# A change to a kernel

A Trainium2 kernel in Tile for eight cores. Each change is traced through the code before it is run; then its result is given, and at the end why.

## The inputs

From the reference program:

~~~python
kernel_name = 'mk_seq_preln_d1_jaxref_r8_76c04f'
_drawn_inputs = setup_float32
def setup_float32(seed: int=0):
    np.random.seed(seed)
    _w = jnp.asarray
    def _L0_attn_setup():
        import jax, jax.numpy as jnp
        import numpy as np
        D_MODEL = 128
        H = 16
        DH = D_MODEL // H
        WIN = 7
        PAD = WIN // 2
        B, L = (2, 512)
        key = jax.random.key(0)
        ks = jax.random.split(key, 12)
        s = lambda k, shape: jax.random.normal(k, shape, dtype=jnp.float32) * 0.02
        return {'x': jax.random.normal(ks[0], (B, L, D_MODEL), dtype=jnp.float32), 'wq': s(ks[1], (D_MODEL, D_MODEL)), 'wk': s(ks[2], (D_MODEL, D_MODEL)), 'wv': s(ks[3], (D_MODEL, D_MODEL)), 'wo': s(ks[4], (D_MODEL, D_MODEL)), 'bo': s(ks[5], (D_MODEL,)), 'cw1': s(ks[6], (H, 32, 1)), 'cb1': s(ks[7], (H, 32)), 'cw2': s(ks[8], (H, 32, 32)), 'cb2': s(ks[9], (H, 32)), 'cw3': s(ks[10], (H, 1, 32)), 'cb3': s(ks[11], (H, 1))}
    _L0_attn_in = _L0_attn_setup()
    def _L0_ffn_setup():
        import jax, jax.numpy as jnp
        import numpy as np
        HIDDEN = 128
        FFN = 512
        NUM_EXPERTS = 8
        TOP_K = 2
        BATCH, SEQ = (2, 256)
        key = jax.random.key(0)
        ks = jax.random.split(key, 6)
        s_h = 1.0 / np.sqrt(HIDDEN)
        s_f = 1.0 / np.sqrt(FFN)
        return {'hidden_states': jax.random.normal(ks[0], (BATCH, SEQ, HIDDEN), jnp.float32), 'gate_w': jax.random.uniform(ks[1], (HIDDEN, NUM_EXPERTS), jnp.float32, -s_h, s_h), 'gate_b': jax.random.uniform(ks[2], (NUM_EXPERTS,), jnp.float32, -s_h, s_h), 'w1': jax.random.uniform(ks[3], (NUM_EXPERTS, HIDDEN, FFN), jnp.float32, -s_h, s_h), 'w3': jax.random.uniform(ks[4], (NUM_EXPERTS, HIDDEN, FFN), jnp.float32, -s_h, s_h), 'w2': jax.random.uniform(ks[5], (NUM_EXPERTS, FFN, HIDDEN), jnp.float32, -s_f, s_f)}
    _L0_ffn_in = _L0_ffn_setup()
    _d = {'L0_attn_x': _L0_attn_in['x'], 'L0_attn_wq': _L0_attn_in['wq'], 'L0_attn_wk': _L0_attn_in['wk'], 'L0_attn_wv': _L0_attn_in['wv'], 'L0_attn_wo': _L0_attn_in['wo'], 'L0_attn_bo': _L0_attn_in['bo'], 'L0_attn_cw1': _L0_attn_in['cw1'], 'L0_attn_cb1': _L0_attn_in['cb1'], 'L0_attn_cw2': _L0_attn_in['cw2'], 'L0_attn_cb2': _L0_attn_in['cb2'], 'L0_attn_cw3': _L0_attn_in['cw3'], 'L0_attn_cb3': _L0_attn_in['cb3'], 'L0_ffn_gate_w': _L0_ffn_in['gate_w'], 'L0_ffn_gate_b': _L0_ffn_in['gate_b'], 'L0_ffn_w1': _L0_ffn_in['w1'], 'L0_ffn_w3': _L0_ffn_in['w3'], 'L0_ffn_w2': _L0_ffn_in['w2']}
    _x0 = _d['L0_attn_x']
    _d['L0_attn_x'] = jax.random.normal(jax.random.fold_in(jax.random.key(0), 1), (4, 1024, 128), dtype=_x0.dtype)
    del _x0
    return _d
def setup_float32(seed=0):
    import zlib
    import numpy as np
    out = dict(_drawn_inputs(seed))
    spreads = {}
    factors = {'L0_attn_wq': 8.0,
     'L0_attn_wk': 8.0,
     'L0_attn_wv': 2.694,
     'L0_attn_cw1': 64.0,
     'L0_attn_cb1': 64.0,
     'L0_attn_cw2': 64.0,
     'L0_attn_cb2': 64.0,
     'L0_attn_cw3': 64.0,
     'L0_ffn_gate_b': 3.245,
     'L0_attn_cb3': 8.0}
    for name, (base, spread) in spreads.items():
        noise = np.random.default_rng([zlib.crc32(name.encode()), seed]).standard_normal(out[name].shape)
        drawn = base * np.exp(spread * noise) if base else spread * noise
        out[name] = jnp.asarray(drawn.astype(out[name].dtype))
    for name, factor in factors.items():
        out[name] = (out[name] * factor).astype(out[name].dtype)
    return out
def setup_inputs():
    return {k: jnp.asarray(v).astype(jnp.bfloat16) for k, v in setup_float32(0).items()}
~~~

## The kernel

This version passes the check below.

~~~python
from concourse import mybir
import concourse.bass as bass
from concourse.ap import AP
from concourse.libnrt import CoreAddress, get_dma_mask_from_physical, logical_to_physical_core_id
F32 = mybir.dt.float32
BF = mybir.dt.bfloat16
U32 = mybir.dt.uint32
ALU = mybir.AluOpType
ACTF = mybir.ActivationFunctionType
AX = mybir.AxisListType
ET = mybir.EngineType
P = 128
D = 128
H = 16
W = 7
T = 512
NE = 8
FF = 512
EPS = 1e-5
def input_shard_spec():
    return {"L0_attn_x": (("core_a", "core_b"), None, None)}
def win(tile_ap, start, n):
    base = tile_ap[:, start:start + n]
    return AP(base.tensor, base.offset, [list(base.ap[0]), [1, W], [1, n]])
def bc(ap, axis, n):
    a = ap.unsqueeze(axis)
    s = list(a.shape)
    s[axis] = n
    return a.to_broadcast(s)
def kernel(tc, ins, outs):
    nc = tc.nc
    out = outs[0]
    I = {k.replace("L0_attn_", "").replace("L0_ffn_", "f_"): v[(slice(None),) * len(v.shape)] for k, v in ins.items()}
    x = I["x"]
    V, S, G, PE, SP = nc.vector, nc.scalar, nc.gpsimd, nc.tensor, nc.sync
    from contextlib import ExitStack
    with ExitStack() as es:
        cst = es.enter_context(tc.sbuf_pool(name="cst", bufs=1))
        wk = es.enter_context(tc.sbuf_pool(name="wk", bufs=2))
        hp = es.enter_context(tc.sbuf_pool(name="hp", bufs=4))
        ps = es.enter_context(tc.tile_pool(name="ps", bufs=4, space=bass.MemoryType.PSUM))
        pm = es.enter_context(tc.tile_pool(name="pm", bufs=2, space=bass.MemoryType.PSUM))
        def sb(shape, dt, name):
            return cst.tile(shape, dt, name=name)
        def psb(shape, dt=F32, name="psg"):
            return ps.tile(shape, dt, name=name, tag="psg")
        half = SP.partition_id() % 2
        halfv = V.partition_id() % 2
        xs = sb([P, 2, 2, D], BF, "xs")
        xr = x[0, bass.ds(half * T, T), :].rearrange("(c p j) d -> c p (j d)", p=P, c=2)
        xh = sb([6, D], BF, "xh")
        wn = sb([P, 4, D], BF, "wn")
        cw2s = sb([P, 4, 32], BF, "cw2s")
        cw1s = sb([P, 4], BF, "cw1s")
        cb1s = sb([P, 4], BF, "cb1s")
        cb2s = sb([P, 4], BF, "cb2s")
        cw3s = sb([P, 4], BF, "cw3s")
        cb3s = sb([1, H], BF, "cb3s")
        bob = sb([P, D], BF, "bob")
        gws = sb([P, NE], BF, "gws")
        gbs = sb([1, NE], BF, "gbs")
        w1s = sb([P, NE, FF], BF, "w1s")
        w3s = sb([P, NE, FF], BF, "w3s")
        w2s = sb([P, NE, 4, D], BF, "w2s")
        for i, k in enumerate(("wq", "wk", "wv")):
            S.dma_start(out=wn[:, i], in_=I[k][:, :])
        for c in range(2):
            SP.dma_start(out=xs[:, c].rearrange("p j d -> p (j d)"), in_=xr[c])
        SP.dma_start(out=xh[:], in_=x[0, 509:515, :])
        with nc.allow_non_contiguous_dma(reason="tiny"):
            SP.dma_start(out=cw1s[:], in_=I["cw1"].rearrange("(t h) j o -> (h j) (t o)", h=4))
            SP.dma_start(out=cb1s[:], in_=I["cb1"].rearrange("(t h) j -> (h j) t", h=4))
            SP.dma_start(out=cw2s[:], in_=I["cw2"].rearrange("(t h) j i -> (h j) t i", h=4))
            SP.dma_start(out=cb2s[:], in_=I["cb2"].rearrange("(t h) j -> (h j) t", h=4))
            SP.dma_start(out=cw3s[:], in_=I["cw3"].rearrange("(t h) o i -> (h i) (t o)", h=4))
        SP.dma_start(out=cb3s[:], in_=I["cb3"].rearrange("h o -> o h"))
        SP.dma_start(out=wn[:, 3], in_=I["wo"][:, :])
        SP.dma_start(out=bob[:], in_=I["bo"].partition_broadcast(P))
        SP.dma_start(out=gws[:], in_=I["f_gate_w"][:, :])
        SP.dma_start(out=gbs[:], in_=I["f_gate_b"].unsqueeze(0))
        for e0, e1 in ((0, 2), (2, 4), (4, 6), (6, 8)):
            SP.dma_start(out=w1s[:, e0:e1], in_=I["f_w1"][e0:e1].rearrange("e d f -> d e f"))
            SP.dma_start(out=w3s[:, e0:e1], in_=I["f_w3"][e0:e1].rearrange("e d f -> d e f"))
            SP.dma_start(out=w2s[:, e0:e1].rearrange("p e c d -> p e (c d)"),
                         in_=I["f_w2"][e0:e1].rearrange("e (p c) d -> p e (c d)", c=4))
        ones = sb([P, P], BF, "ones")
        V.memset(ones[:], 1.0)
        idb = sb([P, P], BF, "idb")
        G.affine_select(out=idb[:], in_=ones[:], pattern=[[-1, P]], compare_op=ALU.is_equal, fill=0.0, base=0, channel_multiplier=1)
        mhalf = sb([P, 5], F32, "mhalf")
        V.memset(mhalf[:], -0.5)
        hmask = sb([6, 2], F32, "hmask")
        V.memset(hmask[:], 1.0)
        G.affine_select(out=hmask[:, 0:1], in_=hmask[:, 0:1], pattern=[[0, 1]], compare_op=ALU.is_ge, fill=0.0, base=-3, channel_multiplier=1)
        G.affine_select(out=hmask[:, 1:2], in_=hmask[:, 1:2], pattern=[[0, 1]], compare_op=ALU.is_ge, fill=0.0, base=2, channel_multiplier=-1)
        posi = sb([P, P], mybir.dt.int32, "posi")
        G.iota(posi[:], pattern=[[1, P]], base=0, channel_multiplier=0)
        pos = sb([P, W], F32, "pos")
        V.tensor_scalar(pos[:], posi[:, 0:W], 1.0 / 6.0, None, ALU.mult)
        bd = sb([P, 4, P], BF, "bd")
        V.memset(bd[:].rearrange("p a b -> p (a b)"), 0.0)
        mv1 = sb([P, 5, 2], F32, "mv1")
        V.memset(mv1[:], 1.0)
        def stats(dst, src, rows=P):
            st = wk.tile([P, 6], F32, name="lnst", bufs=4)
            V.bn_stats(st[:rows], src)
            V.bn_aggr(dst, st[:rows])
        def rstd(mv, n):
            rs = wk.tile([P, n], F32, name="lnrs%d" % n)
            G.tensor_scalar(rs[:], mv[:, :, 1], EPS, None, ALU.add)
            G.tensor_tensor(rs[:], rs[:], mhalf[:, 0:n], ALU.pow)
            return rs
        for c in range(2):
            for j in range(2):
                stats(mv1[:, 2 * c + j], xs[:, c, j])
        stats(mv1[0:6, 4], xh[:], rows=6)
        rs1 = rstd(mv1, 5)
        hB = sb([P, H], BF, "hB")
        G.affine_select(out=hB[:], in_=ones[:, 0:H], pattern=[[-8, H]], compare_op=ALU.is_ge, fill=0.0, base=0, channel_multiplier=1)
        G.affine_select(out=hB[:], in_=hB[:], pattern=[[8, H]], compare_op=ALU.is_ge, fill=0.0, base=7, channel_multiplier=-1)
        m4 = sb([P, 4], BF, "m4")
        G.affine_select(out=m4[:], in_=ones[:, 0:4], pattern=[[-32, 4]], compare_op=ALU.is_ge, fill=0.0, base=0, channel_multiplier=1)
        G.affine_select(out=m4[:], in_=m4[:], pattern=[[32, 4]], compare_op=ALU.is_ge, fill=0.0, base=31, channel_multiplier=-1)
        wT = sb([P, 4, D], BF, "wT")
        pw = psb([P, 4, D], BF)
        for i in range(3):
            PE.transpose(pw[:, i], wn[:, i], idb[:])
        S.copy(wT[:, 0:3], pw[:, 0:3])
        xnT = sb([P, T + 6], BF, "xnT")
        qT = sb([P, T], BF, "qT")
        kT = sb([P, T + 6], BF, "kT")
        vT = sb([P, T + 6], BF, "vT")
        def lnapply(dst, src, mv, rs):
            V.tensor_scalar(dst, src, mv, rs, ALU.subtract, ALU.mult)
        xnh = sb([6, D], BF, "xnh")
        for c in range(2):
            xn = wk.tile([P, 2, D], BF, name="xn1")
            for j in range(2):
                lnapply(xn[:, j], xs[:, c, j], mv1[:, 2 * c + j, 0:1], rs1[:, 2 * c + j:2 * c + j + 1])
            pt = psb([P, 2, P], BF)
            for j in range(2):
                PE.transpose(pt[:, j], xn[:, j], idb[:])
            S.copy(xnT[:, 3 + c * 256:3 + (c + 1) * 256].rearrange("d (p j) -> d j p", j=2), pt[:])
        lnapply(xnh[:], xh[:], mv1[0:6, 4, 0:1], rs1[0:6, 4:5])
        V.tensor_scalar(xnh[:], xnh[:], hmask[:, bass.ds(halfv, 1)], None, ALU.mult)
        pth = psb([P, 6], BF)
        PE.transpose(pth[:], xnh[:], idb[0:6, 0:6])
        V.tensor_copy(xnT[:, 0:3], pth[:, 0:3])
        V.tensor_copy(xnT[:, T + 3:T + 6], pth[:, 3:6])
        for c in range(2):
            o = c * 259
            pk = psb([P, 259])
            PE.matmul(pk[:], lhsT=wT[:, 1], rhs=xnT[:, o:o + 259], start=True, stop=True)
            V.tensor_copy(kT[:, o:o + 259], pk[:])
            pq = psb([P, 256])
            PE.matmul(pq[:], lhsT=wT[:, 0], rhs=xnT[:, 3 + c * 256:3 + (c + 1) * 256], start=True, stop=True)
            S.copy(qT[:, c * 256:(c + 1) * 256], pq[:])
        for h in range(4):
            r = slice(32 * h, 32 * h + 32)
            V.transpose(out=bd[r, :, r], in_=cw2s[r, :, :])
        g1 = sb([P, 4, W], F32, "g1")
        V.tensor_tensor(g1[:], bc(cw1s[:], 2, W), bc(pos[:], 1, 4), ALU.mult)
        V.tensor_tensor(g1[:], g1[:], bc(cb1s[:], 2, W), ALU.add)
        h1c = sb([P, 4, W], BF, "h1c")
        S.activation(h1c[:], g1[:], ACTF.Gelu)
        pc2 = psb([P, 4, W])
        for t in range(4):
            PE.matmul(pc2[:, t], lhsT=bd[:, t], rhs=h1c[:, t], start=True, stop=True)
        g2 = sb([P, 4, W], F32, "g2")
        V.tensor_tensor(g2[:], pc2[:], bc(cb2s[:], 2, W), ALU.add)
        h2c = sb([P, 4, W], F32, "h2c")
        S.activation(h2c[:], g2[:], ACTF.Gelu)
        cw3m = sb([P, 4, 4], BF, "cw3m")
        V.tensor_tensor(cw3m[:], bc(cw3s[:], 2, 4), bc(m4[:], 1, 4), ALU.mult)
        gm = sb([P, W, 4, 4], BF, "gm")
        V.tensor_tensor(gm[:], bc(h2c[:].rearrange("p t w -> p w t"), 3, 4), bc(cw3m[:], 1, W), ALU.mult)
        pc3 = psb([P, W, H])
        PE.matmul(pc3[:], lhsT=ones[:], rhs=gm[:].rearrange("p w t h -> p (w t h)"), start=True, stop=False)
        PE.matmul(pc3[:], lhsT=ones[0:1, :], rhs=bc(cb3s[:], 1, W), start=False, stop=True)
        cmx = sb([P, H], F32, "cmx")
        V.tensor_reduce(cmx[:], pc3[:].rearrange("p w h -> p h w"), AX.X, ALU.max)
        cz = sb([P, W, H], F32, "cz")
        V.tensor_tensor(cz[:], pc3[:], bc(cmx[:], 1, W), ALU.subtract)
        S.activation(cz[:], cz[:], ACTF.Exp)
        csum = sb([P, H], F32, "csum")
        V.tensor_reduce(csum[:], cz[:].rearrange("p w h -> p h w"), AX.X, ALU.add)
        V.reciprocal(csum[:], csum[:])
        conn2 = sb([P, 2, W, H], BF, "conn2")
        V.tensor_tensor(cz[:], cz[:], bc(csum[:], 1, W), ALU.mult)
        V.tensor_copy(conn2[:, 0], cz[:])
        V.tensor_scalar(conn2[:, 1], cz[:], 1e-9, None, ALU.add)
        esel = sb([W * H, W, P], BF, "esel")
        V.memset(esel[:].rearrange("q w d -> q (w d)"), 1.0)
        G.affine_select(out=esel[:].rearrange("q w (h d) -> q w h d", d=8), in_=esel[:].rearrange("q w (h d) -> q w h d", d=8),
                        pattern=[[-16, W], [-1, H], [0, 8]], compare_op=ALU.is_equal, fill=0.0, base=0, channel_multiplier=1)
        xb = sb([P, 2, 2, D], F32, "xb")
        for c in range(2):
            G.tensor_tensor(xb[:, c], xs[:, c], bc(bob[:], 1, 2), ALU.add)
        utri = sb([P, P], BF, "utri")
        G.affine_select(out=utri[:], in_=ones[:], pattern=[[1, P]], compare_op=ALU.is_ge, fill=0.0, base=0, channel_multiplier=-1)
        io8 = sb([P, NE], F32, "io8")
        G.tensor_copy(io8[:], posi[:, 0:NE])
        io1 = sb([P, P], BF, "io1")
        G.tensor_scalar(io1[:], posi[:], 1, None, ALU.add)
        PE.transpose(pw[:, 3], wn[:, 3], idb[:])
        S.copy(wT[:, 3], pw[:, 3])
        fws = []
        for c in range(2):
            prod = wk.tile([P, W, 256], BF, name="prod")
            V.tensor_tensor(prod[:], bc(qT[:, c * 256:(c + 1) * 256], 1, W), win(kT, c * 256, 256), ALU.mult)
            sc = psb([P, 2, W, H])
            for j in range(2):
                for w in range(W):
                    PE.matmul(sc[:, j, w], lhsT=prod[:, w, j * P:(j + 1) * P], rhs=hB[:], start=True, stop=True)
            o = c * 259
            pv = psb([P, 259])
            PE.matmul(pv[:], lhsT=wT[:, 2], rhs=xnT[:, o:o + 259], start=True, stop=True)
            S.copy(vT[:, o:o + 259], pv[:])
            mx = wk.tile([P, 2, H], F32, name="mx")
            V.tensor_reduce(mx[:], sc[:].rearrange("p j w h -> p j h w"), AX.X, ALU.max)
            z = wk.tile([P, 2, W, H], F32, name="z")
            V.tensor_tensor(z[:], sc[:], bc(mx[:], 2, W), ALU.subtract)
            ee = wk.tile([P, 2, W, H], BF, name="ee")
            S.activation(ee[:], z[:], ACTF.Exp, scale=float(8.0 ** -0.5))
            u2 = wk.tile([P, 2, 2, W * H], BF, name="u2")
            V.tensor_tensor(u2[:], bc(ee[:].rearrange("p j w h -> p j (w h)"), 1, 2), bc(conn2[:].rearrange("p k w h -> p k (w h)"), 2, 2), ALU.mult)
            den = wk.tile([P, 2, H], F32, name="den")
            V.tensor_reduce(den[:], u2[:, 1].rearrange("p j (w h) -> p j h w", w=W), AX.X, ALU.add)
            V.reciprocal(den[:], den[:])
            fw = wk.tile([P, 2, W, H], BF, name="fw")
            V.tensor_tensor(fw[:], u2[:, 0].rearrange("p j (w h) -> p j w h", w=W), bc(den[:], 2, W), ALU.mult)
            fws.append(fw)
        every = sb([P, 8, 2, 2, D], BF, "every")
        cc = es.enter_context(tc.collective(replica_groups=[list(range(8))], shared_outs=[every[:]], sems=2))
        of = out.rearrange("b s d -> (b s) d").rearrange("(r c p j) d -> c p r (j d)", p=P, r=8, c=2)
        x2s, xn2s, Gs, Cs = [], [], [], []
        for c in range(2):
            fw = fws[c]
            prod2 = wk.tile([P, W, 256], BF, name="prod2")
            pft = psb([W * H, 2, P], BF)
            for j in range(2):
                PE.transpose(pft[:, j], fw[:, j].rearrange("p w h -> p (w h)"), idb[:])
            fwT = wk.tile([W * H, 256], BF, name="fwT")
            S.copy(fwT[:], pft[:].rearrange("q j p -> q (j p)"))
            for w0, nw in ((0, 2), (2, 2), (4, 2), (6, 1)):
                pf = psb([P, 2, 256])
                for w in range(nw):
                    PE.matmul(pf[:, w], lhsT=esel[:, w0 + w], rhs=fwT[:], start=True, stop=True)
                vw = win(vT, c * 256, 256)[:, w0:w0 + nw]
                V.tensor_tensor(prod2[:, w0:w0 + nw], pf[:, 0:nw], vw, ALU.mult)
            pa = psb([P, 2, D])
            for j in range(2):
                for w in range(W):
                    PE.matmul(pa[:, j], lhsT=prod2[:, w].rearrange("d (p j) -> d j p", j=2)[:, j], rhs=wT[:, 3], start=(w == 0), stop=(w == W - 1))
            x2 = wk.tile([P, 2, D], F32, name="x2")
            V.tensor_tensor(x2[:], pa[:], xb[:, c], ALU.add)
            xn2 = wk.tile([P, 2, D], BF, name="xn2")
            mv2 = wk.tile([P, 2, 2], F32, name="mv2")
            for j in range(2):
                stats(mv2[:, j], x2[:, j])
            rs2 = rstd(mv2, 2)
            for j in range(2):
                lnapply(xn2[:, j], x2[:, j], mv2[:, j, 0:1], rs2[:, j:j + 1])
            pt = psb([P, 2, P], BF)
            for j in range(2):
                PE.transpose(pt[:, j], xn2[:, j], idb[:])
            xn2T = wk.tile([P, 256], BF, name="xn2T")
            S.copy(xn2T[:], pt[:].rearrange("d j p -> d (j p)"))
            pg = psb([P, 2, NE])
            for j in range(2):
                PE.matmul(pg[:, j], lhsT=xn2T[:, j * P:(j + 1) * P], rhs=gws[:], start=True, stop=False)
                PE.matmul(pg[:, j], lhsT=ones[0:1, :], rhs=gbs[:], start=False, stop=True)
            lg = wk.tile([P, 2, NE], F32, name="lg")
            V.tensor_copy(lg[:], pg[:])
            m8 = wk.tile([P, 2, 8], F32, name="m8")
            i8 = wk.tile([P, 2, 8], U32, name="i8")
            for j in range(2):
                V.max(m8[:, j], lg[:, j])
                V.max_index(i8[:, j], m8[:, j], lg[:, j])
            fi = wk.tile([P, 2, 2], F32, name="fi")
            V.tensor_copy(fi[:], i8[:, :, 0:2])
            oh = wk.tile([P, 2, 2, NE], F32, name="oh")
            V.tensor_tensor(oh[:], bc(bc(io8[:], 1, 2), 1, 2), bc(fi[:].rearrange("p j k -> p k j"), 3, NE), ALU.is_equal)
            sel = wk.tile([P, 2, NE], BF, name="sel")
            V.tensor_tensor(sel[:], oh[:, 0], oh[:, 1], ALU.add)
            pp = psb([P, 2, NE])
            PE.matmul(pp[:, 0], lhsT=utri[:], rhs=sel[:, 0], start=True, stop=True)
            PE.matmul(pp[:, 1], lhsT=ones[:], rhs=sel[:, 0], start=True, stop=False)
            PE.matmul(pp[:, 1], lhsT=utri[:], rhs=sel[:, 1], start=False, stop=True)
            pm_ = wk.tile([P, 2, NE], BF, name="posm")
            V.tensor_tensor(pm_[:], pp[:], sel[:], ALU.mult)
            Gt = wk.tile([P, 2, NE, P], BF, name="Gt")
            for j in range(2):
                V.tensor_tensor(Gt[:, j], bc(io1[:], 1, NE), bc(pm_[:, j], 2, P), ALU.is_equal)
            dl = wk.tile([P, 2], F32, name="dl")
            V.tensor_tensor(dl[:], m8[:, :, 0], m8[:, :, 1], ALU.subtract)
            th = wk.tile([P, 2], F32, name="th")
            S.activation(th[:], dl[:], ACTF.Tanh, scale=0.5)
            ww = wk.tile([P, 2, 2], F32, name="ww")
            G.tensor_scalar(ww[:, 0], th[:], 0.5, 0.5, ALU.mult, ALU.add)
            G.tensor_scalar(ww[:, 1], th[:], -0.5, 0.5, ALU.mult, ALU.add)
            G.tensor_tensor(oh[:], oh[:], bc(ww[:], 3, NE), ALU.mult)
            cw = wk.tile([P, 2, NE], BF, name="cw")
            G.tensor_tensor(cw[:], oh[:, 0], oh[:, 1], ALU.add)
            Ct = wk.tile([P, 2, NE, P], BF, name="Ct")
            for j in range(2):
                G.tensor_tensor(Ct[:, j], Gt[:, j], bc(cw[:, j], 2, P), ALU.mult)
            x2s.append(x2); xn2s.append(xn2); Gs.append(Gt); Cs.append(Ct)
        def moe(c):
            xn2, Gt, Ct = xn2s[c], Gs[c], Cs[c]
            xg = wk.tile([P, NE, P], BF, name="xg")
            ysb = wk.tile([P, NE, P], BF, name="ysb")
            CT = wk.tile([P, 2, NE, P], BF, name="CT")
            for q in range(2):
                px = psb([P, 4, P])
                for j in range(2):
                    PE.matmul(px[:], lhsT=xn2[:, j], rhs=Gt[:, j, 4 * q:4 * q + 4], start=(j == 0), stop=(j == 1))
                (S.copy if q == 0 else V.tensor_copy)(xg[:, 4 * q:4 * q + 4], px[:])
            for e in range(NE):
                p1 = pm.tile([P, 4, P], F32, name="p1")
                p3 = pm.tile([P, 4, P], F32, name="p3")
                for f in range(4):
                    PE.matmul(p1[:, f], lhsT=w1s[:, e].rearrange("d (p c) -> d c p", c=4)[:, f], rhs=xg[:, e], start=True, stop=True)
                for f in range(4):
                    PE.matmul(p3[:, f], lhsT=w3s[:, e].rearrange("d (p c) -> d c p", c=4)[:, f], rhs=xg[:, e], start=True, stop=True)
                s1 = hp.tile([P, 4, P], BF, name="s1")
                S.activation(s1[:], p1[:], ACTF.Silu)
                hh = hp.tile([P, 4, P], BF, name="hh")
                V.tensor_tensor(hh[:], s1[:], p3[:], ALU.mult)
                if e % 4 == 0:
                    pys = psb([P, 4, P])
                for f in range(4):
                    PE.matmul(pys[:, e % 4], lhsT=hh[:, f], rhs=w2s[:, e, f], start=(f == 0), stop=(f == 3))
                if e % 4 == 3:
                    (S.copy if e == 3 else V.tensor_copy)(ysb[:, e - 3:e + 1], pys[:])
                if e in (1, 4):
                    j = e // 4
                    pct = psb([P, NE, P], BF)
                    for k in range(NE):
                        PE.transpose(pct[:, k], Ct[:, j, k], idb[:])
                    S.copy(CT[:, j], pct[:])
            yp = psb([P, 2, D])
            for e in range(NE):
                for j in range(2):
                    PE.matmul(yp[:, j], lhsT=CT[:, j, e], rhs=ysb[:, e], start=(e == 0 and j == 0), stop=(e == NE - 1), skip_group_check=True)
            mine = wk.tile([P, 2, D], BF, name="mine")
            V.tensor_tensor(mine[:], yp[:], x2s[c][:], ALU.add)
            return mine
        mines = [moe(0), moe(1)]
        def send(c):
            mine = mines[c]
            for arm in tc.SwitchCoreId([ET.Pool, ET.SP], n=128):
                r = arm.logical % 8
                base = arm.logical - r
                dst = logical_to_physical_core_id(base, 0)
                if r == 0:
                    if c == 0:
                        cc.wait_entry_barrier(synchronizes=[every[:]])
                    G.tensor_copy(every[:, 0, c], mine[:])
                    tot = sum(bin(get_dma_mask_from_physical(logical_to_physical_core_id(base + q, 0), dst)).count("1") for q in range(1, 8))
                    cc.wait_inc(cc.sems[c], tot, acquire=[every[:, :, c]])
                    SP.dma_start(out=of[c], in_=every[:, :, c].rearrange("p r j d -> p r (j d)"))
                else:
                    me = logical_to_physical_core_id(arm.logical, 0)
                    pa_ = CoreAddress.from_physical(dst)
                    cc.remote_dma(every[:, r, c], mine[:], remote_sem=cc.sems[c], pid=pa_.pnc, routing_id=pa_.rid,
                                  dma_engine_mask=get_dma_mask_from_physical(me, dst))
        send(0)
        send(1)
~~~

## The check

Each version is built for the chip and then run in the instruction-level simulator with its race detector on. The run must end, and the outputs must be finite and agree with the reference within bounds. A version can fail by a data race, a semaphore race, a deadlock, NaN or inf, wrong values, a read of memory that it has not written, or a refusal by the build. The simulator fills memory that was never written with NaN and refuses most reads of bytes that still belong to an earlier tile. Tile gives a tile its slot at its first write; tiles of one tag take their slots in the order in which the code first writes them, while other ready work may be reordered; a deadlock over slots is found when the kernel is built. The race detector takes semaphore waits and drains, with what follows from them, as order. Queue order serves between TensorE's matmuls and transposes, except in the row-tile case below; on another engine it does not order a compute instruction's write after an earlier compute instruction's read, whatever the distance. It also counts as data races, when nothing orders them, two engines on one PSUM bank and 32-partition quadrant, reads included; two matmuls from different row tiles of one tiling mode into one bank and quadrant; and two Pool instructions in which different Q7 cores both read or both write the same 16 partitions, the cores being counted from each operand's start partition. A wait on an engine's compute instruction covers its earlier compute instructions. Most reads of SBUF or PSUM bytes last written under another tensor's name are refused, padding included.

## Change 1, to the kernel above

~~~diff
--- before.py
+++ after.py
@@ -38,12 +38,12 @@
         cst = es.enter_context(tc.sbuf_pool(name="cst", bufs=1))
         wk = es.enter_context(tc.sbuf_pool(name="wk", bufs=2))
         hp = es.enter_context(tc.sbuf_pool(name="hp", bufs=4))
-        ps = es.enter_context(tc.tile_pool(name="ps", bufs=4, space=bass.MemoryType.PSUM))
+        ps = es.enter_context(tc.tile_pool(name="ps", bufs=2, space=bass.MemoryType.PSUM))
         pm = es.enter_context(tc.tile_pool(name="pm", bufs=2, space=bass.MemoryType.PSUM))
         def sb(shape, dt, name):
             return cst.tile(shape, dt, name=name)
-        def psb(shape, dt=F32, name="psg"):
-            return ps.tile(shape, dt, name=name, tag="psg")
+        def psb(c, shape, dt=F32):
+            return ps.tile(shape, dt, name="psg%d" % c, tag="psg%d" % c)
         half = SP.partition_id() % 2
         halfv = V.partition_id() % 2
         xs = sb([P, 2, 2, D], BF, "xs")
@@ -62,15 +62,16 @@
         w1s = sb([P, NE, FF], BF, "w1s")
         w3s = sb([P, NE, FF], BF, "w3s")
         w2s = sb([P, NE, 4, D], BF, "w2s")
+        with nc.allow_non_contiguous_dma(reason="tiny"):
+            S.dma_start(out=cw1s[:], in_=I["cw1"].rearrange("(t h) j o -> (h j) (t o)", h=4))
+            S.dma_start(out=cb1s[:], in_=I["cb1"].rearrange("(t h) j -> (h j) t", h=4))
+            S.dma_start(out=cw2s[:], in_=I["cw2"].rearrange("(t h) j i -> (h j) t i", h=4))
         for i, k in enumerate(("wq", "wk", "wv")):
             S.dma_start(out=wn[:, i], in_=I[k][:, :])
         for c in range(2):
             SP.dma_start(out=xs[:, c].rearrange("p j d -> p (j d)"), in_=xr[c])
         SP.dma_start(out=xh[:], in_=x[0, 509:515, :])
         with nc.allow_non_contiguous_dma(reason="tiny"):
-            SP.dma_start(out=cw1s[:], in_=I["cw1"].rearrange("(t h) j o -> (h j) (t o)", h=4))
-            SP.dma_start(out=cb1s[:], in_=I["cb1"].rearrange("(t h) j -> (h j) t", h=4))
-            SP.dma_start(out=cw2s[:], in_=I["cw2"].rearrange("(t h) j i -> (h j) t i", h=4))
             SP.dma_start(out=cb2s[:], in_=I["cb2"].rearrange("(t h) j -> (h j) t", h=4))
             SP.dma_start(out=cw3s[:], in_=I["cw3"].rearrange("(t h) o i -> (h i) (t o)", h=4))
         SP.dma_start(out=cb3s[:], in_=I["cb3"].rearrange("h o -> o h"))
@@ -85,10 +86,20 @@
                          in_=I["f_w2"][e0:e1].rearrange("e (p c) d -> p e (c d)", c=4))
         ones = sb([P, P], BF, "ones")
         V.memset(ones[:], 1.0)
+        esel = sb([W * H, W, P], BF, "esel")
+        V.memset(esel[:].rearrange("q w d -> q (w d)"), 1.0)
         idb = sb([P, P], BF, "idb")
         G.affine_select(out=idb[:], in_=ones[:], pattern=[[-1, P]], compare_op=ALU.is_equal, fill=0.0, base=0, channel_multiplier=1)
         mhalf = sb([P, 5], F32, "mhalf")
         V.memset(mhalf[:], -0.5)
+        G.affine_select(out=esel[:].rearrange("q w (h d) -> q w h d", d=8), in_=esel[:].rearrange("q w (h d) -> q w h d", d=8),
+                        pattern=[[-16, W], [-1, H], [0, 8]], compare_op=ALU.is_equal, fill=0.0, base=0, channel_multiplier=1)
+        hB = sb([P, H], BF, "hB")
+        G.affine_select(out=hB[:], in_=ones[:, 0:H], pattern=[[-8, H]], compare_op=ALU.is_ge, fill=0.0, base=0, channel_multiplier=1)
+        G.affine_select(out=hB[:], in_=hB[:], pattern=[[8, H]], compare_op=ALU.is_ge, fill=0.0, base=7, channel_multiplier=-1)
+        m4 = sb([P, 4], BF, "m4")
+        G.affine_select(out=m4[:], in_=ones[:, 0:4], pattern=[[-32, 4]], compare_op=ALU.is_ge, fill=0.0, base=0, channel_multiplier=1)
+        G.affine_select(out=m4[:], in_=m4[:], pattern=[[32, 4]], compare_op=ALU.is_ge, fill=0.0, base=31, channel_multiplier=-1)
         hmask = sb([6, 2], F32, "hmask")
         V.memset(hmask[:], 1.0)
         G.affine_select(out=hmask[:, 0:1], in_=hmask[:, 0:1], pattern=[[0, 1]], compare_op=ALU.is_ge, fill=0.0, base=-3, channel_multiplier=1)
@@ -107,7 +118,7 @@
             V.bn_aggr(dst, st[:rows])
         def rstd(mv, n):
             rs = wk.tile([P, n], F32, name="lnrs%d" % n)
-            G.tensor_scalar(rs[:], mv[:, :, 1], EPS, None, ALU.add)
+            G.tensor_scalar(rs[:], mv[:, :, 1], EPS, 1.0, ALU.add, ALU.mult)
             G.tensor_tensor(rs[:], rs[:], mhalf[:, 0:n], ALU.pow)
             return rs
         for c in range(2):
@@ -115,46 +126,6 @@
                 stats(mv1[:, 2 * c + j], xs[:, c, j])
         stats(mv1[0:6, 4], xh[:], rows=6)
         rs1 = rstd(mv1, 5)
-        hB = sb([P, H], BF, "hB")
-        G.affine_select(out=hB[:], in_=ones[:, 0:H], pattern=[[-8, H]], compare_op=ALU.is_ge, fill=0.0, base=0, channel_multiplier=1)
-        G.affine_select(out=hB[:], in_=hB[:], pattern=[[8, H]], compare_op=ALU.is_ge, fill=0.0, base=7, channel_multiplier=-1)
-        m4 = sb([P, 4], BF, "m4")
-        G.affine_select(out=m4[:], in_=ones[:, 0:4], pattern=[[-32, 4]], compare_op=ALU.is_ge, fill=0.0, base=0, channel_multiplier=1)
-        G.affine_select(out=m4[:], in_=m4[:], pattern=[[32, 4]], compare_op=ALU.is_ge, fill=0.0, base=31, channel_multiplier=-1)
-        wT = sb([P, 4, D], BF, "wT")
-        pw = psb([P, 4, D], BF)
-        for i in range(3):
-            PE.transpose(pw[:, i], wn[:, i], idb[:])
-        S.copy(wT[:, 0:3], pw[:, 0:3])
-        xnT = sb([P, T + 6], BF, "xnT")
-        qT = sb([P, T], BF, "qT")
-        kT = sb([P, T + 6], BF, "kT")
-        vT = sb([P, T + 6], BF, "vT")
-        def lnapply(dst, src, mv, rs):
-            V.tensor_scalar(dst, src, mv, rs, ALU.subtract, ALU.mult)
-        xnh = sb([6, D], BF, "xnh")
-        for c in range(2):
-            xn = wk.tile([P, 2, D], BF, name="xn1")
-            for j in range(2):
-                lnapply(xn[:, j], xs[:, c, j], mv1[:, 2 * c + j, 0:1], rs1[:, 2 * c + j:2 * c + j + 1])
-            pt = psb([P, 2, P], BF)
-            for j in range(2):
-                PE.transpose(pt[:, j], xn[:, j], idb[:])
-            S.copy(xnT[:, 3 + c * 256:3 + (c + 1) * 256].rearrange("d (p j) -> d j p", j=2), pt[:])
-        lnapply(xnh[:], xh[:], mv1[0:6, 4, 0:1], rs1[0:6, 4:5])
-        V.tensor_scalar(xnh[:], xnh[:], hmask[:, bass.ds(halfv, 1)], None, ALU.mult)
-        pth = psb([P, 6], BF)
-        PE.transpose(pth[:], xnh[:], idb[0:6, 0:6])
-        V.tensor_copy(xnT[:, 0:3], pth[:, 0:3])
-        V.tensor_copy(xnT[:, T + 3:T + 6], pth[:, 3:6])
-        for c in range(2):
-            o = c * 259
-            pk = psb([P, 259])
-            PE.matmul(pk[:], lhsT=wT[:, 1], rhs=xnT[:, o:o + 259], start=True, stop=True)
-            V.tensor_copy(kT[:, o:o + 259], pk[:])
-            pq = psb([P, 256])
-            PE.matmul(pq[:], lhsT=wT[:, 0], rhs=xnT[:, 3 + c * 256:3 + (c + 1) * 256], start=True, stop=True)
-            S.copy(qT[:, c * 256:(c + 1) * 256], pq[:])
         for h in range(4):
             r = slice(32 * h, 32 * h + 32)
             V.transpose(out=bd[r, :, r], in_=cw2s[r, :, :])
@@ -163,18 +134,20 @@
         V.tensor_tensor(g1[:], g1[:], bc(cb1s[:], 2, W), ALU.add)
         h1c = sb([P, 4, W], BF, "h1c")
         S.activation(h1c[:], g1[:], ACTF.Gelu)
-        pc2 = psb([P, 4, W])
+        pc2 = psb(1, [P, 4, W])
         for t in range(4):
             PE.matmul(pc2[:, t], lhsT=bd[:, t], rhs=h1c[:, t], start=True, stop=True)
         g2 = sb([P, 4, W], F32, "g2")
         V.tensor_tensor(g2[:], pc2[:], bc(cb2s[:], 2, W), ALU.add)
         h2c = sb([P, 4, W], F32, "h2c")
         S.activation(h2c[:], g2[:], ACTF.Gelu)
+        warm = sb([P, 1], F32, "warm")
+        S.activation(warm[:], h2c[:, 0, 0:1], ACTF.Exp)
         cw3m = sb([P, 4, 4], BF, "cw3m")
         V.tensor_tensor(cw3m[:], bc(cw3s[:], 2, 4), bc(m4[:], 1, 4), ALU.mult)
         gm = sb([P, W, 4, 4], BF, "gm")
         V.tensor_tensor(gm[:], bc(h2c[:].rearrange("p t w -> p w t"), 3, 4), bc(cw3m[:], 1, W), ALU.mult)
-        pc3 = psb([P, W, H])
+        pc3 = psb(1, [P, W, H])
         PE.matmul(pc3[:], lhsT=ones[:], rhs=gm[:].rearrange("p w t h -> p (w t h)"), start=True, stop=False)
         PE.matmul(pc3[:], lhsT=ones[0:1, :], rhs=bc(cb3s[:], 1, W), start=False, stop=True)
         cmx = sb([P, H], F32, "cmx")
@@ -189,10 +162,40 @@
         V.tensor_tensor(cz[:], cz[:], bc(csum[:], 1, W), ALU.mult)
         V.tensor_copy(conn2[:, 0], cz[:])
         V.tensor_scalar(conn2[:, 1], cz[:], 1e-9, None, ALU.add)
-        esel = sb([W * H, W, P], BF, "esel")
-        V.memset(esel[:].rearrange("q w d -> q (w d)"), 1.0)
-        G.affine_select(out=esel[:].rearrange("q w (h d) -> q w h d", d=8), in_=esel[:].rearrange("q w (h d) -> q w h d", d=8),
-                        pattern=[[-16, W], [-1, H], [0, 8]], compare_op=ALU.is_equal, fill=0.0, base=0, channel_multiplier=1)
+        wT = sb([P, 4, D], BF, "wT")
+        pw = psb(0, [P, 3, D], BF)
+        for i in range(3):
+            PE.transpose(pw[:, i], wn[:, i], idb[:])
+        S.copy(wT[:, 0:3], pw[:, 0:3])
+        xnT = sb([P, T + 6], BF, "xnT")
+        qT = sb([P, T], BF, "qT")
+        kT = sb([P, T + 6], BF, "kT")
+        vT = sb([P, T + 6], BF, "vT")
+        def lnapply(dst, src, mv, rs):
+            V.tensor_scalar(dst, src, mv, rs, ALU.subtract, ALU.mult)
+        xnh = sb([6, D], BF, "xnh")
+        for c in range(2):
+            xn = wk.tile([P, 2, D], BF, name="xn1")
+            for j in range(2):
+                lnapply(xn[:, j], xs[:, c, j], mv1[:, 2 * c + j, 0:1], rs1[:, 2 * c + j:2 * c + j + 1])
+            pt = psb(c, [P, 2, P], BF)
+            for j in range(2):
+                PE.transpose(pt[:, j], xn[:, j], idb[:])
+            S.copy(xnT[:, 3 + c * 256:3 + (c + 1) * 256].rearrange("d (p j) -> d j p", j=2), pt[:])
+        lnapply(xnh[:], xh[:], mv1[0:6, 4, 0:1], rs1[0:6, 4:5])
+        V.tensor_scalar(xnh[:], xnh[:], hmask[:, bass.ds(halfv, 1)], None, ALU.mult)
+        pth = psb(1, [P, 6], BF)
+        PE.transpose(pth[:], xnh[:], idb[0:6, 0:6])
+        V.tensor_copy(xnT[:, 0:3], pth[:, 0:3])
+        V.tensor_copy(xnT[:, T + 3:T + 6], pth[:, 3:6])
+        for c in range(2):
+            o = c * 259
+            pk = psb(c, [P, 259])
+            PE.matmul(pk[:], lhsT=wT[:, 1], rhs=xnT[:, o:o + 259], start=True, stop=True)
+            V.tensor_copy(kT[:, o:o + 259], pk[:])
+            pq = psb(c, [P, 256])
+            PE.matmul(pq[:], lhsT=wT[:, 0], rhs=xnT[:, 3 + c * 256:3 + (c + 1) * 256], start=True, stop=True)
+            S.copy(qT[:, c * 256:(c + 1) * 256], pq[:])
         xb = sb([P, 2, 2, D], F32, "xb")
         for c in range(2):
             G.tensor_tensor(xb[:, c], xs[:, c], bc(bob[:], 1, 2), ALU.add)
@@ -200,20 +203,24 @@
         G.affine_select(out=utri[:], in_=ones[:], pattern=[[1, P]], compare_op=ALU.is_ge, fill=0.0, base=0, channel_multiplier=-1)
         io8 = sb([P, NE], F32, "io8")
         G.tensor_copy(io8[:], posi[:, 0:NE])
-        io1 = sb([P, P], BF, "io1")
-        G.tensor_scalar(io1[:], posi[:], 1, None, ALU.add)
-        PE.transpose(pw[:, 3], wn[:, 3], idb[:])
-        S.copy(wT[:, 3], pw[:, 3])
-        fws = []
+        io1 = sb([P, P, NE], BF, "io1")
+        G.iota(io1[:], pattern=[[1, P], [0, NE]], base=1, channel_multiplier=0, allow_small_or_imprecise_dtypes=True)
+        pwo = psb(1, [P, D], BF)
+        PE.transpose(pwo[:], wn[:, 3], idb[:])
+        S.copy(wT[:, 3], pwo[:])
+        every = sb([P, 8, 2, 2, D], BF, "every")
+        cc = es.enter_context(tc.collective(replica_groups=[list(range(8))], shared_outs=[every[:]], sems=2))
+        of = out.rearrange("b s d -> (b s) d").rearrange("(r c p j) d -> c p r (j d)", p=P, r=8, c=2)
+        x2s, xn2s, Gs, Cs = [], [], [], []
         for c in range(2):
             prod = wk.tile([P, W, 256], BF, name="prod")
             V.tensor_tensor(prod[:], bc(qT[:, c * 256:(c + 1) * 256], 1, W), win(kT, c * 256, 256), ALU.mult)
-            sc = psb([P, 2, W, H])
+            sc = psb(c, [P, 2, W, H])
             for j in range(2):
                 for w in range(W):
                     PE.matmul(sc[:, j, w], lhsT=prod[:, w, j * P:(j + 1) * P], rhs=hB[:], start=True, stop=True)
             o = c * 259
-            pv = psb([P, 259])
+            pv = psb(c, [P, 259])
             PE.matmul(pv[:], lhsT=wT[:, 2], rhs=xnT[:, o:o + 259], start=True, stop=True)
             S.copy(vT[:, o:o + 259], pv[:])
             mx = wk.tile([P, 2, H], F32, name="mx")
@@ -229,26 +236,19 @@
             V.reciprocal(den[:], den[:])
             fw = wk.tile([P, 2, W, H], BF, name="fw")
             V.tensor_tensor(fw[:], u2[:, 0].rearrange("p j (w h) -> p j w h", w=W), bc(den[:], 2, W), ALU.mult)
-            fws.append(fw)
-        every = sb([P, 8, 2, 2, D], BF, "every")
-        cc = es.enter_context(tc.collective(replica_groups=[list(range(8))], shared_outs=[every[:]], sems=2))
-        of = out.rearrange("b s d -> (b s) d").rearrange("(r c p j) d -> c p r (j d)", p=P, r=8, c=2)
-        x2s, xn2s, Gs, Cs = [], [], [], []
-        for c in range(2):
-            fw = fws[c]
             prod2 = wk.tile([P, W, 256], BF, name="prod2")
-            pft = psb([W * H, 2, P], BF)
+            pft = psb(c, [W * H, 2, P], BF)
             for j in range(2):
                 PE.transpose(pft[:, j], fw[:, j].rearrange("p w h -> p (w h)"), idb[:])
             fwT = wk.tile([W * H, 256], BF, name="fwT")
             S.copy(fwT[:], pft[:].rearrange("q j p -> q (j p)"))
             for w0, nw in ((0, 2), (2, 2), (4, 2), (6, 1)):
-                pf = psb([P, 2, 256])
+                pf = psb(c, [P, 2, 256])
                 for w in range(nw):
                     PE.matmul(pf[:, w], lhsT=esel[:, w0 + w], rhs=fwT[:], start=True, stop=True)
                 vw = win(vT, c * 256, 256)[:, w0:w0 + nw]
                 V.tensor_tensor(prod2[:, w0:w0 + nw], pf[:, 0:nw], vw, ALU.mult)
-            pa = psb([P, 2, D])
+            pa = psb(c, [P, 2, D])
             for j in range(2):
                 for w in range(W):
                     PE.matmul(pa[:, j], lhsT=prod2[:, w].rearrange("d (p j) -> d j p", j=2)[:, j], rhs=wT[:, 3], start=(w == 0), stop=(w == W - 1))
@@ -261,12 +261,12 @@
             rs2 = rstd(mv2, 2)
             for j in range(2):
                 lnapply(xn2[:, j], x2[:, j], mv2[:, j, 0:1], rs2[:, j:j + 1])
-            pt = psb([P, 2, P], BF)
+            pt = psb(c, [P, 2, P], BF)
             for j in range(2):
                 PE.transpose(pt[:, j], xn2[:, j], idb[:])
             xn2T = wk.tile([P, 256], BF, name="xn2T")
             S.copy(xn2T[:], pt[:].rearrange("d j p -> d (j p)"))
-            pg = psb([P, 2, NE])
+            pg = psb(c, [P, 2, NE])
             for j in range(2):
                 PE.matmul(pg[:, j], lhsT=xn2T[:, j * P:(j + 1) * P], rhs=gws[:], start=True, stop=False)
                 PE.matmul(pg[:, j], lhsT=ones[0:1, :], rhs=gbs[:], start=False, stop=True)
@@ -283,15 +283,15 @@
             V.tensor_tensor(oh[:], bc(bc(io8[:], 1, 2), 1, 2), bc(fi[:].rearrange("p j k -> p k j"), 3, NE), ALU.is_equal)
             sel = wk.tile([P, 2, NE], BF, name="sel")
             V.tensor_tensor(sel[:], oh[:, 0], oh[:, 1], ALU.add)
-            pp = psb([P, 2, NE])
+            pp = psb(c, [P, 2, NE])
             PE.matmul(pp[:, 0], lhsT=utri[:], rhs=sel[:, 0], start=True, stop=True)
             PE.matmul(pp[:, 1], lhsT=ones[:], rhs=sel[:, 0], start=True, stop=False)
             PE.matmul(pp[:, 1], lhsT=utri[:], rhs=sel[:, 1], start=False, stop=True)
             pm_ = wk.tile([P, 2, NE], BF, name="posm")
             V.tensor_tensor(pm_[:], pp[:], sel[:], ALU.mult)
-            Gt = wk.tile([P, 2, NE, P], BF, name="Gt")
-            for j in range(2):
-                V.tensor_tensor(Gt[:, j], bc(io1[:], 1, NE), bc(pm_[:, j], 2, P), ALU.is_equal)
+            Gt = wk.tile([P, 2, P, NE], BF, name="Gt")
+            for j in range(2):
+                V.tensor_tensor(Gt[:, j], io1[:], bc(pm_[:, j], 1, P), ALU.is_equal)
             dl = wk.tile([P, 2], F32, name="dl")
             V.tensor_tensor(dl[:], m8[:, :, 0], m8[:, :, 1], ALU.subtract)
             th = wk.tile([P, 2], F32, name="th")
@@ -302,9 +302,9 @@
             G.tensor_tensor(oh[:], oh[:], bc(ww[:], 3, NE), ALU.mult)
             cw = wk.tile([P, 2, NE], BF, name="cw")
             G.tensor_tensor(cw[:], oh[:, 0], oh[:, 1], ALU.add)
-            Ct = wk.tile([P, 2, NE, P], BF, name="Ct")
-            for j in range(2):
-                G.tensor_tensor(Ct[:, j], Gt[:, j], bc(cw[:, j], 2, P), ALU.mult)
+            Ct = wk.tile([P, 2, P, NE], BF, name="Ct")
+            for j in range(2):
+                G.tensor_tensor(Ct[:, j], Gt[:, j], bc(cw[:, j], 1, P), ALU.mult)
             x2s.append(x2); xn2s.append(xn2); Gs.append(Gt); Cs.append(Ct)
         def moe(c):
             xn2, Gt, Ct = xn2s[c], Gs[c], Cs[c]
@@ -312,10 +312,10 @@
             ysb = wk.tile([P, NE, P], BF, name="ysb")
             CT = wk.tile([P, 2, NE, P], BF, name="CT")
             for q in range(2):
-                px = psb([P, 4, P])
+                px = psb(c, [P, P // 2, NE])
                 for j in range(2):
-                    PE.matmul(px[:], lhsT=xn2[:, j], rhs=Gt[:, j, 4 * q:4 * q + 4], start=(j == 0), stop=(j == 1))
-                (S.copy if q == 0 else V.tensor_copy)(xg[:, 4 * q:4 * q + 4], px[:])
+                    PE.matmul(px[:], lhsT=xn2[:, j], rhs=Gt[:, j, 64 * q:64 * q + 64], start=(j == 0), stop=(j == 1))
+                (S.copy if q == 0 else V.tensor_copy)(xg[:, :, 64 * q:64 * q + 64], px[:].rearrange("d s e -> d e s"))
             for e in range(NE):
                 p1 = pm.tile([P, 4, P], F32, name="p1")
                 p3 = pm.tile([P, 4, P], F32, name="p3")
@@ -328,18 +328,18 @@
                 hh = hp.tile([P, 4, P], BF, name="hh")
                 V.tensor_tensor(hh[:], s1[:], p3[:], ALU.mult)
                 if e % 4 == 0:
-                    pys = psb([P, 4, P])
+                    pys = psb(c, [P, 4, P])
                 for f in range(4):
                     PE.matmul(pys[:, e % 4], lhsT=hh[:, f], rhs=w2s[:, e, f], start=(f == 0), stop=(f == 3))
                 if e % 4 == 3:
                     (S.copy if e == 3 else V.tensor_copy)(ysb[:, e - 3:e + 1], pys[:])
                 if e in (1, 4):
                     j = e // 4
-                    pct = psb([P, NE, P], BF)
+                    pct = psb(c, [P, NE, P], BF)
                     for k in range(NE):
-                        PE.transpose(pct[:, k], Ct[:, j, k], idb[:])
+                        PE.transpose(pct[:, k], Ct[:, j, :, k], idb[:])
                     S.copy(CT[:, j], pct[:])
-            yp = psb([P, 2, D])
+            yp = psb(c, [P, 2, D])
             for e in range(NE):
                 for j in range(2):
                     PE.matmul(yp[:, j], lhsT=CT[:, j, e], rhs=ysb[:, e], start=(e == 0 and j == 0), stop=(e == NE - 1), skip_group_check=True)
~~~

### Trace

1. Hunks in order.
 - `ps` goes from `bufs=4` to `bufs=2`, and `psb(c, ...)` picks tag `psg0` or `psg1`.
 - The loads of `cw1s`, `cb1s`, `cw2s` move from the SP queue to the ACT queue, ahead of `wn`.
 - `esel`, `hB` and `m4` are built earlier.
 - `rstd` gets a second op, `ALU.mult` by 1.0.
 - The first three transposes of `wn`, the `lnapply` calls of layer norm 1 and the `kT`/`qT` projections move after the connection network. `pc2` and `pc3` take tag `psg1`, and `warm` is new.
 - `pw` shrinks to three blocks; `pwo` holds the fourth. `io1` becomes `[P, P, NE]`, made by `G.iota`.
 - The two `for c in range(2)` loops (attention scores plus `vT`; output projection plus routing) become one loop, and `fws` disappears.
 - `Gt` and `Ct` become `[P, 2, P, NE]`. `px` is `[P, 64, 8]`, `xg` is written through a rearranged view, and the transposes read `Ct[:, j, :, k]`.

2. PSUM space. `ps` has two tags of two buffers. The largest tile is `[P, 4, P]` F32, 2048 bytes, one bank, so 4 banks. `pm` has `p1` and `p3`, two buffers each of 2048 bytes: 4 banks. The sum is 8, and the Trainium skill's PSUM page gives 8 banks per partition. It fits exactly.

3. Can two slots per tag deadlock? In `moe(c)` the first writes under `psg{c}` are px(q=0) in slot A, px(q=1) in B, pys(e=0) in A after the first copy to `xg`, then pct(e=1) in B after the second.
 - pys(e=0) is freed by the copy at e=3, pct(e=1) by `S.copy(CT[:, j], pct[:])`.
 - pys(e=4) takes a slot, then pct(e=4) takes the other. `yp` needs either, and both are freed by copies that do not depend on `yp`.
 - At most two are live together. In the attention loop sc and pv are live together. pft waits for a release by `z` (the last reader of `sc`) or the `vT` copy, and neither reads pft. No cycle appears.

4. The moved loads. `cw2s` is read by `V.transpose(out=bd[r, :, r], in_=cw2s[r, :, :])` after its DMA in code order, and `g1` reads `cw1s` and `cb1s` after theirs. Tile places the semaphores. `cb2s`, `cw3s`, `cb3s` remain loaded above their reads. This closes.

5. The earlier constants. `esel` is memset by VectorE, then selected in place by Pool over partitions 0 to 111. `hB` and `m4` read `ones`, memset earlier. All operands are in SBUF, and each in-place pass starts at partition 0 on both sides, so each Q7 core reads its own partitions. The added `ALU.mult` by 1.0 leaves the value unchanged. `warm` reads `h2c[:, 0, 0:1]`, written just above by the Gelu.

6. `pw` and `wT`. `wT[:, 0:3]` is copied before `kT`/`qT` read blocks 1 and 0. Block 3 is written by `S.copy(wT[:, 3], pwo[:])`, ahead of the loop whose `pa` matmuls read it. `xnT` columns 3 to 514 come from the two copies, 0 to 2 and 515 to 517 from `pth`. `T + 6` = 518, so all are written before `kT` reads them.

7. The merged loop: which columns of `vT` exist when the first trip reads them? The write is
 `S.copy(vT[:, o:o + 259], pv[:])` with `o = c * 259`.
 - Trip c=0 writes columns 0 to 258; trip c=1 writes 259 to 517.
 - The read is `vw = win(vT, c * 256, 256)[:, w0:w0 + nw]`, where `win` has steps `[1, W], [1, n]`. Window row w at c=0 covers columns w to w + 255.
 - w=0: 0 to 255. w=3: 3 to 258, still inside. w=4: 4 to 259. w=5: 5 to 260. w=6: 6 to 261.
 - So the groups (4,2) and (6,1) at c=0 read columns 259, 260 and 261.

8. Does something else write those columns first? `vT = sb([P, T + 6], BF, "vT")` is followed by no memset, and the only write is the copy in the loop. Before the change both copies ran in the first loop, so columns 259 to 261 were filled before any `prod2`. After it, the c=1 copy stands after the c=0 reads in code order.
 - Tile takes its dependencies from the order of the code. The c=0 read followed by the c=1 write is a write after a read, so the copy waits for the product. No schedule can place it ahead.

9. The same question for `kT`: `win(kT, c * 256, 256)` also reaches column 261 at c=0. Its two projections are in a separate loop that finishes, in code order, before the merged loop. `kT` is whole, which closes that place.

10. Following the unwritten columns. `vT` is in `cst` with one buffer and its own name, so no earlier tile has owned the bytes; they are never written and hold the simulator's NaN fill.
 - `V.tensor_tensor(prod2[:, w0:w0 + nw], pf[:, 0:nw], vw, ALU.mult)` with w0=4 multiplies finite `pf` by NaN at column 255 of w=4 and columns 254, 255 of w=5. Then w=6 gives columns 253 to 255.
 - `pa` contracts over the partition dimension, so tokens 253 to 255 of the chunk become NaN in all 128 model columns, and so does `x2`. With the interleaved view these are partitions 126 and 127.
 - They pass into `xn2`, the gate and the routing, and the px matmul mixes tokens, so NaN spreads further.

11. The remaining hunks.
 - `G.iota(io1[:], pattern=[[1, P], [0, NE]], base=1, ...)` gives 1 to 128, exact in BF16. `Gt[:, j]` compares `[P, 128, 8]` with `bc(pm_[:, j], 1, P)`, the same shape.
 - `px` is 64·8 = 512 fp32, one bank. `xg[:, :, 64 * q:64 * q + 64]` receives `px` as `d e s`, shape 8 by 64 on both sides.
 - `Ct[:, j, :, k]` is a `[P, 128]` slice with step 8; the output `pct[:, k]` keeps its shape. `io1` grows by 1792 bytes only, a small increase.
 - These close.

12. Weighing. Step 7 gives a fault certain on every schedule and every core: a read of three unwritten columns of `vT`. No slot cycle or illegal operand was found ahead of it. The read is in cause a read of unwritten memory, but those bytes never belonged to another tile, so they carry the NaN fill instead of meeting the refusal for a stale tile. The forecast is that NaN appears first in `prod2` at c=0, w0=4; a report naming the unwritten read itself is the second likeliest form.

Verdict before the run: it produces NaN or inf (chance of passing: 3 in 100).

### Result

The version read memory that it had not written, or went out of bounds.

~~~text
concourse.bass_interp.WorkerFailure: Worker process crashed during simulation: 1 (exit code 1), 2 (exit code 1), 3 (exit code 1), 4 (exit code 1), 5 (exit code 1), 6 (exit code 1), 7 (exit code 1), 8 (exit code 1)
Worker 1 raised RuntimeError: Attempt to read data for sbuf tensor vT_249 (id: 53) accessed memory that's partially uninitialized
(The other workers' errors are in this exception's `raised`, and on stderr.)
~~~

## Trying a fix

Steps 7 and 8 found it: `vT_249` is `vT`, whose columns 259 to 261 are partly uninitialized at trip c=0. A repair must write both halves before that trip; the `kT`/`qT` loop, whose shape step 9 clears, has `wT[:, 2]` and all of `xnT`.

~~~diff
--- before.py
+++ after.py
@@ -197,4 +197,7 @@
             PE.matmul(pq[:], lhsT=wT[:, 0], rhs=xnT[:, 3 + c * 256:3 + (c + 1) * 256], start=True, stop=True)
             S.copy(qT[:, c * 256:(c + 1) * 256], pq[:])
+            pv = psb(c, [P, 259])
+            PE.matmul(pv[:], lhsT=wT[:, 2], rhs=xnT[:, o:o + 259], start=True, stop=True)
+            S.copy(vT[:, o:o + 259], pv[:])
         xb = sb([P, 2, 2, D], F32, "xb")
         for c in range(2):
@@ -220,8 +223,4 @@
                 for w in range(W):
                     PE.matmul(sc[:, j, w], lhsT=prod[:, w, j * P:(j + 1) * P], rhs=hB[:], start=True, stop=True)
-            o = c * 259
-            pv = psb(c, [P, 259])
-            PE.matmul(pv[:], lhsT=wT[:, 2], rhs=xnT[:, o:o + 259], start=True, stop=True)
-            S.copy(vT[:, o:o + 259], pv[:])
             mx = wk.tile([P, 2, H], F32, name="mx")
             V.tensor_reduce(mx[:], sc[:].rearrange("p j w h -> p j h w"), AX.X, ALU.max)
~~~

Both copies now fill columns 0 to 517 of `vT` before any `win(vT, ...)` read in code order, so Tile orders those reads after them. PSUM stays at 8 banks; `pv` takes a `psg0` or `psg1` slot after `pq`, and each of these tiles is freed by a copy that needs no later tile. The remaining risk is a second fault in the reordered `Gt`, `Ct` and `px` layouts, whose shapes and indices agree. Passing is likely. Chance of passing: 90 in 100.

The patched version passed the check.

The pass confirms that `vT` is whole when read; the patched version was not run on a chip. The patch cures the fault and gives up the `vT` projection's place in the merged loop. "must write both halves" is false: 262 columns in trip 0, `pv` widened there, would do. "columns 259 to 261 are partly uninitialized" is false: they are wholly unwritten at trip c=0, and it is the memory of the whole read that is partly uninitialized.

## Why change 1 failed

The rule is the check's: most reads may not touch memory that was never written. In the passing kernel both copies into `vT` stood in an earlier loop than any `prod2`, and that order protected the window reads.

A chip would be harmed too: by the code, three columns hold whatever SBUF held and enter `prod2` for tokens 253 to 255 of chunk 0 (not run).

The trace in hindsight. Steps 7, 8 and 9 decide the case, and they hold.

The forecast form of failure, however, differs from the result. Step 12 is false in "The forecast is that NaN appears first in `prod2` at c=0, w0=4": the simulator refused the partly unwritten read itself, before any NaN was reported in `prod2`. Step 12 did name the unwritten read as second likeliest.

In step 10 the product with NaN and its spread were not reached, and "they are never written" is too strong, since trip c=1 writes those columns later in code order. The result shows that the build met no slot deadlock in the failing version, and the pass of the patched version supports steps 2, 3 and 11.

To carry over. When two loops over chunks are merged, check whether the consumer's window in one trip reaches columns that no producer has written by then; here a 7-wide window over 256 columns needs columns up to 261 while the trip writes up to 258.
